# A change to a kernel

A Trainium2 kernel in raw Bass. Each change is traced through the code before it is run; then its result is given, and at the end why.

## The inputs

From the reference program:

~~~python
kernel_name = 'mk_gnn_preln_d1_gnn_r8_00ccca'
_drawn_inputs = setup_inputs
def setup_inputs(seed: int=0):
    np.random.seed(seed)
    _w = jnp.asarray
    def _rec_inputs():
        import jax
        import jax.numpy as jnp
        _gk = jax.random.key(seed)
        x = -0.0003713 + 1 * jax.random.normal(jax.random.fold_in(_gk, 1), (6250, 256), jnp.float32)
        _s = jax.random.randint(jax.random.fold_in(_gk, 2), (50000,), 0, 6250, jnp.int32)
        _d = jax.random.randint(jax.random.fold_in(_gk, 3), (50000,), 0, 6250, jnp.int32)
        _loop = jnp.arange(6250, dtype=jnp.int32)
        src = jnp.concatenate([_s, _d, _loop])
        dst = jnp.concatenate([_d, _s, _loop])
        _o = jnp.argsort(dst, stable=True)
        src = src[_o]
        dst = dst[_o]
        edge_attr_64 = -9.77346e-05 + 0.999888 * jax.random.normal(jax.random.fold_in(_gk, 12), (106250, 64), jnp.float32)
        return (x, src, dst, edge_attr_64)
    x, src, dst, edge_attr_64 = _rec_inputs()
    def _L0_gnn_setup():
        import jax, jax.numpy as jnp
        import numpy as np
        ALPHA = 0.2
        key = jax.random.key(seed)
        ks = jax.random.split(key, 6)
        N, E, F_IN, F_OUT, E_DIM = (6250, 100000, 256, 256, 64)
        h = jax.random.normal(ks[0], (N, F_IN), dtype=jnp.float32)
        e_feat = jax.random.normal(ks[1], (E, E_DIM), dtype=jnp.float32)
        W = jax.random.normal(ks[2], (F_OUT, F_IN), dtype=jnp.float32) * (1.0 / np.sqrt(F_IN))
        A = jax.random.normal(ks[3], (1, 2 * F_OUT + E_DIM), dtype=jnp.float32) * 0.05
        src = jax.random.randint(ks[4], (E,), 0, N, dtype=jnp.int32)
        dst = jax.random.randint(ks[5], (E,), 0, N, dtype=jnp.int32)
        return {'h': h, 'e_feat': e_feat, 'W': W, 'A': A, 'src': src, 'dst': dst}
    _L0_gnn_all = _L0_gnn_setup()
    _L0_gnn_in = {k: v for k, v in _L0_gnn_all.items() if k in ('W', 'A')}
    del _L0_gnn_all
    return {'x': x, 'src': src, 'dst': dst, 'edge_attr_64': edge_attr_64, 'L0_gnn_W': _L0_gnn_in['W'], 'L0_gnn_A': _L0_gnn_in['A']}
def setup_inputs(seed=0):
    import zlib
    import numpy as np
    out = dict(_drawn_inputs(seed))
    spreads = {}
    factors = {}
    for name, (base, spread) in spreads.items():
        noise = np.random.default_rng([zlib.crc32(name.encode()), seed]).standard_normal(out[name].shape)
        drawn = base * np.exp(spread * noise) if base else spread * noise
        out[name] = jnp.asarray(drawn.astype(out[name].dtype))
    for name, factor in factors.items():
        out[name] = (out[name] * factor).astype(out[name].dtype)
    return out
~~~

## The kernel

This version passes the check below. Parts that the changes do not touch are left out, as marked.

~~~python
from contextlib import ExitStack
import concourse.bass as bass
from concourse import mybir
from concourse.alu_op_type import AluOpType as ALU
ACT = mybir.ActivationFunctionType
F32 = mybir.dt.float32
BF16 = mybir.dt.bfloat16
I32 = mybir.dt.int32
I16 = mybir.dt.int16
AX = mybir.AxisListType
SLOPE = 0.2
EPS = 1e-5
# ... lines 13 to 15 left out
HALO = 64
# ... lines 17 to 19 left out
def on_row(table, index_column):
    return dict(in_=table, in_offset=bass.IndirectOffsetOnAxis(ap=index_column, axis=0), out_offset=None)
class Step:
    def __init__(self, c, i=None):
        self.c, self.i = c, i
    def times(self, m, add=0):
        rest = m * self.c + add
        if self.i is None:
            return rest
        assert rest >= 0, "a wait's value stays above zero"
        return UNROLL * m * self.i + rest
    def turns(self, n, d=0):
        rest = (self.c + d) // n
        return rest if self.i is None else UNROLL // n * self.i + rest
    def plus(self, d):
        return Step(self.c + d, self.i)
def wait(engine, semaphore, value):
    if not isinstance(value, int) or value > 0:
        engine.wait_ge(semaphore, value)
def gnn_kernel(nc, x, src, dst, edge_attr, W, A, out):
    N, F = x.shape
    E, FE = edge_attr.shape
    PN = 125
    TN, EP = N // PN, E // PN
    WN = CH = 128
    NW, NC = -(-N // WN), -(-E // CH)
    LAST_N, LAST_E = N - WN * (NW - 1), E - CH * (NC - 1)
    assert N == TN * PN and E == EP * PN and F == 256
    KF = F // 128
    ONE, S, ROW = F, F + 1, F + 2
# ... lines 50 to 58 left out
    NB = NW
    assert G * (NW - 1) < NC - 1 and NC <= G * NB - 1
    WIDE = CH + 2 * HALO
# ... lines 62 to 67 left out
    dst16_pad = nc.dram_tensor("dst16_pad", (NB * G * CH,), I16).ap()
# ... lines 69 to 71 left out
    with ExitStack() as top:
# ... lines 73 to 76 left out
        def sem(name, where=top):
            return where.enter_context(nc.semaphore(name))
        d_all = sb("d_all", [PN, TN], F32)
        d3 = sb("d3", [WN, NW + 3, 3], BF16)
        node_id = sb("node_id", [WN, NW + 3], F32)
        iota = sb("iota", [CH, 3 * WN], F32)
        src_all = sb("src_all", [CH, NB * G], I32)
        rel_all = sb("rel_all", [CH, NB * G], F32)
        flag = sb("flag", [1, 1], I32)
        ae_bc = sb("ae_bc", [CH, FE], F32)
        WT = sb("WT", [128, KF, F], F32)
# ... lines 88 to 90 left out
        dst_wide = sb("dst_wide", [G, 2, WIDE], I32)
# ... lines 92 to 98 left out
        with ExitStack() as ctx:
# ... lines 100 to 117 left out
            first_node = sb("first_node", [CH, NB, G], I32, ctx)
# ... lines 119 to 196 left out
            def steps(engine, one):
                for k in range(NS):
                    one(Step(k))
            with nc.Block() as block:
                @block.sync
                def _(sp):
# ... lines 203 to 217 left out
                    for p, n in ((0, FRONT_P), (FRONT_P, PN - 1 - FRONT_P)):
                        sp.dma_start(line[p:p + n, :], bass.AP(tensor=dst.tensor, offset=dst.offset + EP * p,
# ... lines 220 to 235 left out
                    ends = NB * G * CH - CH - E
# ... lines 237 to 244 left out
                def _(pool):
# ... lines 246 to 251 left out
                    nc.gpsimd.iota(first_node[:], pattern=[[WN, NB], [0, G]], base=0,
# ... lines 253 to 256 left out
                    nc.gpsimd.tensor_copy(node_id[:], node_i[:]).then_inc(iotas, 1)
# ... lines 258 to 289 left out
                def _(pe):
# ... lines 291 to 339 left out
                    for k in range(NS):
# ... lines 341 to 349 left out
                        one(Step(k))
# ... lines 351 to 353 left out
                def _(act):
# ... lines 355 to 360 left out
                    def relu(k, j):
# ... lines 362 to 364 left out
                        nc.scalar.activation(hs[:, NT * k.c + j, 0:F], x_all[:, bass.ds(k.times(NT, j), 1), :]
                                             .rearrange("p a f -> p (a f)"), ACT.Relu,
                                             bias=shift[:, h, j:j + 1], scale=rstd[:, h, j:j + 1]).then_inc(h_made, 1)
                    def move(k, q):
                        wait(act, h_turned, k.times(NP, q + 1))
                        nc.scalar.copy(hT[:, q].rearrange("p t f n -> p (t f n)"),
                                       turn_ps[:, q, 0:2 * KF * PN]).then_inc(hT_kept, 1)
                    def one(k):
                        for j in range(2, NT):
# ... lines 374 to 376 left out
                            if j == 3 and k.c == 0:
                                root(k.plus(1))
                        if k.c + 2 < NS:
                            root(k.plus(2))
                        if k.c + 1 < NS:
                            relu(k.plus(1), 0)
                            relu(k.plus(1), 1)
                        wait(act, dots_done, k.times(1, 1))
                        nc.scalar.copy(hs[:, NT * k.c + ON_POOL:NT * k.c + ON_POOL + ON_PE, S], dots_ps[:, :, 0]).then_inc(s_kept, 1)
                        nc.scalar.copy(d_all[:, bass.ds(k.times(NT, ON_POOL), ON_PE)], dots_ps[:, :, 1]).then_inc(dots_free, 1)
# ... lines 387 to 391 left out
                    root(Step(0))
                    act.wait_ge(hs_set, 1)
                    relu(Step(0), 0)
                    relu(Step(0), 1)
                    act.wait_ge(wt_turned, 1)
                    nc.scalar.copy(WT[:].rearrange("p a f -> p (a f)"), wt_ps[:]).then_inc(wt_kept, 1)
                    act.sem_inc(dots_free, 1)
                    def keep_src(q):
                        act.wait_ge(src_turned, q + 1)
                        nc.scalar.copy(src_all[:, 5 * RB * q:5 * RB * (q + 1)],
                                       turned_rows[0][0:CH, 0:5 * RB]).then_inc(src_kept, 1)
                    for k in range(NS):
                        if k == 3:
                            keep_src(0)
                            act.wait_ge(src_kept, 1)
                            for n in range(2):
                                nc.scalar.copy(index[:, n, :], src_all[:, G * n:G * n + G]).then_inc(index_made, 1)
                        one(Step(k))
                    keep_src(1)
                @block.vector
                def _(dve):
# ... lines 413 to 420 left out
                    def edges():
# ... lines 422 to 441 left out
                        tests = ((rel[:, 1:NB, 0], ALU.min, -1, -WN), (rel[:, 0:NW, SHARED + 1], ALU.min, -1, 0),
# ... lines 443 to 453 left out
                    def spread(k):
                        h = k.c % 2
                        total = nt[f"sum{h}"]
                        for j in range(NT):
                            if j % GRP == 0:
                                wait(dve, x_in[k.c][j // GRP], 32)
                            nc.vector.bn_stats(stats[:, j, :], x_all[:, bass.ds(k.times(NT, j), 1), :]
# ... lines 461 to 492 left out
                    nc.vector.memset(dst_wide[:, 0], -PAD_NODE).then_inc(wide_set, 1)
# ... lines 494 to 496 left out
                    nc.vector.memset(d3[:], 0.0).then_inc(d3_set, 1)
                    nc.vector.memset(rel_all[:], -float(PAD_NODE)).then_inc(rows_kept, 1)
                    spread(Step(0))
                    roots(Step(0))
# ... lines 501 to 504 left out
                    spread(Step(1))
                    roots(Step(1))
                    for k in range(NS):
                        if k + 1 == NS:
                            edges()
                        if k + 2 < NS:
                            spread(Step(k + 2))
                        for j in range(ON_DVE):
                            dot(Step(k), j)
                        if k + 2 < NS:
                            roots(Step(k + 2))
# ... lines 516 to 524 left out
def sorted_path(nc, g):
    d_all, d3, node_id, iota, ae_bc, WT, ident, uv_bc, rows, hs, late_d = (g[k] for k in (
        "d_all", "d3", "node_id", "iota", "ae_bc", "WT", "ident", "uv_bc", "rows", "hs", "late_d"))
# ... lines 528 to 530 left out
    index, dst_wide, gathered, wide_set = (g[k] for k in ("index", "dst_wide", "gathered", "wide_set"))
# ... lines 532 to 534 left out
    WN, CH, NW, NC, NB, G, F, FE, KF, ROW, S, WIDE = (g[k] for k in (
        "WN", "CH", "NW", "NC", "NB", "G", "F", "FE", "KF", "ROW", "S", "WIDE"))
# ... lines 537 to 550 left out
    def in_window(w, n):
        kb, b = chunk_list[n]
        if w.i is not None:
            return True
        if kb == -1 and b < G + 1 - drift.get(w.c, SHARED):
            return False
        if kb == 1 and b > drift.get(w.c + 1, SHARED):
            return False
        return 0 <= G * (w.c + kb) - 1 + b < NC
    def part_of(w, part):
        return [n for n in (last_parts if w.i is None and w.c == NW - 1 else parts)[part] if in_window(w, n)]
    with ExitStack() as ctx:
        def sb(name, shape, dt):
            return ctx.enter_context(nc.sbuf_tensor(name, shape, dt))
        def ps(name, shape):
            return ctx.enter_context(nc.psum_tensor(name, shape, F32))
        def sem(name):
            return ctx.enter_context(nc.semaphore(name))
        FULL = 128
        product = sb("product", [PN, 2, F], F32)
        d_rows = sb("d_rows", [NW, WN], F32)
        rest = sb("rest", [WN, 2, NW], F32)
        x_now = sb("x_now", [WN, 2, F], F32)
        ef = sb("ef", [CH, 2, G, FE], F32)
        ef_a = sb("ef_a", [CH, G, FE], F32)
        ee = sb("ee", [CH, 2, G], F32)
        r = sb("r", [CH, 2, G + 2], F32)
        dst_bc = sb("dst_bc", [128, 2, GE], I16)
        is_dst = sb("is_dst", [WN, GE + (LEFT + RIGHT) * CH], BF16)
        apart = sb("apart", [WN, GE + (LEFT + RIGHT) * CH], BF16)
        one_col = sb("one_col", [WN, 1], F32)
        d3_now = sb("d3_now", [WN, 2, 3, 3], BF16)
        id_now = sb("id_now", [WN, 2, 3], F32)
        d_dst = sb("d_dst", [CH, G], F32)
        fall = sb("fall", [G, WIDE - 1], F32)
        cut = sb("cut", [G, 2, WIDE - 1], F32)
        fwd = sb("fwd", [G, WIDE], F32)
        bwd = sb("bwd", [G, WIDE], F32)
        top = sb("top", [G, CH], F32)
        both = sb("both", [CH, 2, G], F32)
        leaky = sb("leaky", [CH, 2, G], F32)
        below = sb("below", [CH, G], F32)
        ex = sb("ex", [CH, 2, G], F32)
        rel = sb("rel", [CH, 2, G], F32)
        wts = sb("wts", [CH, PER_WINDOW, WN], F32)
        den = sb("den", [WN, 2], F32)
        agg = sb("agg", [WN, F], F32)
        aggT = sb("aggT", [128, KF, WN], F32)
        o = sb("o", [WN, 2, F], F32)
        acc = ps("acc", [WN, 2, 512])
        z_ps = ps("z_ps", [WN, F])
        turned_bank = ps("turned_bank", [128, 512])
        aggT_ps = turned_bank[:, 0:KF * WN].rearrange("p (k n) -> p k n", k=KF)
        steps_ps = turned_bank[0:G, KF * WN:KF * WN + WIDE]
        d_ps = ps("d_ps", [CH, 2, 512])
        turn_bank = ps("turn_bank", [CH, 512])
        three_ps = turn_bank[0:G, 0:3 * CH]
        wide_ps = three_ps[:, CH - HALO:2 * CH + HALO]
        top_ps = turn_bank[:, 3 * CH:3 * CH + G]
        held_ps = ps("held_ps", [CH, 512])
        ae_ps, iota_ps = held_ps[:, 0:FE], held_ps[:, FE:FE + 3 * WN]
        d_made = sem("d_made")
        d_out = sem("d_out")
        d_in = sem("d_in")
        d_turned = sem("d_turned")
        split = sem("split")
        x_now_in = [sem(f"x_now_in{h}") for h in range(2)]
        loaded = [sem(f"loaded{h}") for h in range(2)]
        prepared = sem("prepared")
        index_kept = sem("index_kept")
        d_rows_set = sem("d_rows_set")
        head_gathered = sem("head_gathered")
        slot_free = sem("slot_free")
        ef_a_made = sem("ef_a_made")
        ee_made = sem("ee_made")
        ae_kept = sem("ae_kept")
        iota_kept = sem("iota_kept")
        r_cleared = sem("r_cleared")
        r_made = sem("r_made")
        r_passed = sem("r_passed")
        wide_turned = sem("wide_turned")
# ... lines 632 to 637 stand in the diff
        d_kept = sem("d_kept")
        steps_kept = sem("steps_kept")
        d_side_kept = sem("d_side_kept")
        fall_made = sem("fall_made")
        scanned = sem("scanned")
        top_made = sem("top_made")
        top_turned = sem("top_turned")
        near_made = sem("near_made")
        both_made = sem("both_made")
        leaky_made = sem("leaky_made")
        below_made = sem("below_made")
        ex_made = sem("ex_made")
        rel_kept = sem("rel_kept")
        wts_made = sem("wts_made")
        wts_used = sem("wts_used")
        den_made = sem("den_made")
        agg_made = sem("agg_made")
        agg_turned = sem("agg_turned")
        aggT_kept = sem("aggT_kept")
        z_made = sem("z_made")
        o_made = sem("o_made")
        stored = [sem(f"stored{h}") for h in range(2)]
        pool_at = sem("pool_at")
        pe_at = sem("pe_at")
        def steps(engine, one):
            turns = (NW - 2) // UNROLL - 1
            for c in range(UNROLL):
                one(Step(c))
            with engine.Fori(0, turns) as i:
                for c in range(UNROLL):
                    one(Step(UNROLL + c, i))
            for c in range(UNROLL + UNROLL * turns, NW + 2):
                one(Step(c))
        def has(k, d, n):
            return k.i is not None or 0 <= k.c + d < n
        def is_last(k):
            return k.i is None and k.c == NB - 1
        def is_again(k):
            return k.i is None and k.c == NB
        def window_rows(w):
            if w.i is None and w.c == NW - 1:
                return ((0, LAST_N // 16 * 16), (LAST_N // 16 * 16, LAST_N % 16))
            return ((0, WN),)
        def ends(k):
            at = [GE * k - CH - HALO + CH * g for g in range(G)]
            cols = [(max(0, -a), min(WIDE, E - a)) for a in at]
            whole = [g for g in range(G) if cols[g] == (0, WIDE)]
            return [(whole[0], whole[-1] + 1, 0, WIDE)] + [
                (g, g + 1, *cols[g]) for g in range(G) if g not in whole and cols[g][0] < cols[g][1]]
        assert (NW - 1) % 2 == 0
        def loads_to(k):
            more = 0 if k.c % 2 else len(ends(0)) - 1
            if k.i is None and k.c == NW - 1:
                more += len(ends(NW - 1)) - 1 + 1
            return 16 * (3 * k.turns(2, 2) + more)
        def if_sorted(engine, body):
            bad = engine.value_load(flag[0:1, 0:1], min_val=0, max_val=1)
            with engine.If(bad == 0):
                body()
            with engine.Else():
                engine.nop()
        with nc.Block() as block:
            @block.sync
            def _(sp):
                def load(k):
                    h = k.c % 2
                    edges = k.times(GE)
                    wait(sp, prepared, k.times(1, -1))
                    if has(k, 1, NW):
                        sp.dma_start(ef[:, h], edge_attr[bass.ds(edges, GE), :].rearrange(
                            "(g p) c -> p g c", p=CH)).then_inc(loaded[h], 16)
                    else:
                        sp.dma_start(ef[:, h, 0:FULL_CHUNKS], edge_attr[edges:edges + CH * FULL_CHUNKS, :].rearrange(
                            "(g p) c -> p g c", p=CH)).then_inc(loaded[h], 16)
                        sp.dma_start(ef[0:LAST_E, h, FULL_CHUNKS], edge_attr[E - LAST_E:E, :]).then_inc(loaded[h], 16)
                    sp.dma_start(dst_bc[:, h], dst16_pad[bass.ds(edges, GE)].partition_broadcast(128)
                                 ).then_inc(loaded[h], 16)
                    if k.i is None and k.c in (0, NW - 1):
                        sp.wait_ge(wide_set, 1 if k.c == 0 else 2)
                        for g0, g1, c0, c1 in ends(k.c):
                            at = GE * k.c - CH - HALO + CH * g0 + c0
                            sp.dma_start(dst_wide[g0:g1, h, c0:c1],
                                         bass.AP(tensor=dst.tensor, offset=dst.offset + at, ap=[[CH, g1 - g0], [1, c1 - c0]])
                                         ).then_inc(loaded[h], 16)
                    else:
                        at = dst[bass.ds(k.times(GE, -CH - HALO), (G - 1) * CH + WIDE)]
                        sp.dma_start(dst_wide[:, h], bass.AP(tensor=at.tensor, offset=at.offset, ap=[[CH, G], [1, WIDE]])
                                     ).then_inc(loaded[h], 16)
                def one(k):
                    h = k.c % 2
                    if has(k, 2, NB):
                        load(k.plus(2))
                    if has(k, -1, NW):
                        w = k.plus(-1)
                        for p, n in window_rows(w):
                            sp.dma_start(x_now[p:p + n, 1 - h], x[bass.ds(w.times(WN, p), n), :]
                                         ).then_inc(x_now_in[1 - h], 16)
                    if has(k, -2, NW):
                        w = k.plus(-2)
                        wait(sp, o_made, k.times(1, -1))
                        for p, n in window_rows(w):
                            sp.dma_start(out[bass.ds(w.times(WN, p), n), :], o[p:p + n, h]).then_inc(stored[h], 16)
                def body():
                    load(Step(0))
                    load(Step(1))
# ... lines 743 to 753 left out
            def _(pool):
                def one(k):
                    s = k.c % UNROLL
                    if not has(k, 0, NW):
# ... lines 758 to 760 left out
                    pool.sem_inc(pool_at, 1)
                    for j in range(G if has(k, 1, NW) else IN_LAST):
                        done = head_gathered if is_last(k) and j < HEAD else gathered[s]
                        pool.indirect_dma_start(out=rows[:, s, j, :],
                                                **on_row(table, index[:, s, j:j + 1])).then_inc(done, 16)
                def body():
                    pool.sem_inc(slot_free, 1)
# ... lines 768 to 771 left out
            def _(pe):
                def targets(k):
                    h = k.c % 2
                    wait(pe, d3_kept, k.times(1, 1))
                    wait(pe, is_dst_made, k.times(3, 3))
                    wait(pe, d_kept, k.times(1, -1))
                    here = [b for b in range(G) if k.i is not None or G * k.c - 1 + b < NC]
                    for b in here:
# ... lines 780 to 785 left out
                        for n, (one_hot, w) in enumerate(hot):
                            mm = nc.tensor.matmul(d_ps[:, h, 3 * b:3 * b + 3], one_hot, d3_now[:, h, w, :],
                                                  start=(n == 0), stop=(n == len(hot) - 1))
                    mm.then_inc(d_summed, 1)
                def sums(w, part):
# ... lines 791 to 803 left out
                    if part == 0 and mine:
                        pe.wait_ge(wts_used, w.times(5, 0))
                        pe.sem_inc(slot_free, 1)
# ... lines 807 to 810 left out
                    for n in range(3):
                        mm = nc.tensor.transpose(three_ps[:, CH * n:CH * n + CH], r[:, h, n:n + G], ident[0:CH, 0:CH])
                    mm.then_inc(wide_turned, 1)
                def turn_top(k):
                    wait(pe, top_made, k.times(1, 1))
                    pe.sem_inc(pe_at, 1)
                    nc.tensor.transpose(top_ps, top[:], ident[0:G, 0:G]).then_inc(top_turned, 1)
                def turn_agg(k):
                    wait(pe, agg_made, k.times(1, 1))
                    wait(pe, aggT_kept, k.times(1))
                    for c in range(KF):
                        mm = nc.tensor.transpose(aggT_ps[:, c, :], agg[:, 128 * c:128 * c + 128], ident[0:WN, 0:WN])
                    mm.then_inc(agg_turned, 1)
                def outer(k):
                    wait(pe, aggT_kept, k.times(1, 1))
                    wait(pe, o_made, k.times(1))
                    for c in range(KF):
                        mm = nc.tensor.matmul(z_ps[:], aggT[:, c, :], WT[:, c, :], start=(c == 0), stop=(c == KF - 1))
                    mm.then_inc(z_made, 1)
                def last(k):
                    w = k.plus(-1)
                    wait(pe, agg_made, k.times(1, -2))
                    sums(w, 0)
                    sums(w, 1)
                    wide(k, k.c % 2)
                    turn_agg(k.plus(-2))
                    sums(w, 2)
                    turn_top(k)
                    outer(k.plus(-2))
                    sums(w, 3)
                    sums(w, 4)
                def again(k):
                    w = k.plus(-1)
                    wide(k, w.c % 2)
                    wait(pe, agg_made, k.times(1, -2))
                    sums(w, 0)
                    turn_top(k)
                    sums(w, 1)
                    turn_agg(k.plus(-2))
                    outer(k.plus(-2))
                    for part in range(HEAD_PARTS, 5):
                        sums(w, part)
                def one(k):
                    if is_last(k):
                        last(k)
                        return
                    if is_again(k):
                        again(k)
                        return
                    w = k.plus(-1)
                    if has(k, -1, NW):
                        wait(pe, agg_made, k.times(1, -2))
                        sums(w, 0)
                        sums(w, 1)
                    if has(k, -2, NW):
                        turn_agg(k.plus(-2))
                    if has(k, -1, NW):
                        sums(w, 2)
                    if has(k, -2, NW):
                        outer(k.plus(-2))
                    if has(k, 0, NB):
                        wide(k, k.c % 2)
                    if has(k, -1, NW):
                        sums(w, 3)
                    if has(k, 0, NB):
                        turn_top(k)
                    if has(k, 1, NB):
                        targets(k.plus(1))
                    if has(k, -1, NW):
                        sums(w, 4)
                def body():
                    pe.wait_ge(d_in, 32)
                    nc.tensor.transpose(z_ps[:, 0:NW], d_rows[:], ident[0:NW, 0:NW]).then_inc(d_turned, 1)
                    targets(Step(0))
                    steps(pe, one)
                if_sorted(pe, body)
            @block.scalar
            def _(act):
                def indices(k):
                    nc.scalar.copy(index[:, k.c % UNROLL, :], src_all[:, bass.ds(k.times(G), G)]).then_inc(index_kept, 1)
# ... lines 891 to 898 stand in the diff
                    for to, of, w in views:
                        nc.scalar.activation(apart[:, to], dst_bc[0:WN, h, of], ACT.Abs, scale=-1.0,
                                             bias=id_now[:, h, w:w + 1]).then_inc(apart_made, 1)
                    wait(act, d_summed, k.times(1))
                    act.wait_ge(apart_made, k.times(3, 3))
                    for to, of, w in views:
                        nc.scalar.activation(is_dst[:, to], apart[:, to], ACT.Relu, scale=-1.0,
                                             bias=one_col[:]).then_inc(is_dst_made, 1)
                def one(k):
                    h = k.c % 2
                    if has(k, 2, NW):
                        indices(k.plus(2))
                    if has(k, -2, NW):
                        wait(act, den_made, k.times(2, -2))
                        wait(act, agg_turned, k.times(1, -2))
                        nc.scalar.mul(agg[:], acc[:, h, 0:F], den[:, 1:2]).then_inc(agg_made, 1)
                        wait(act, agg_turned, k.times(1, -1))
# ... lines 916 to 951 stand in the diff
                    nc.vector.tensor_scalar(cut[:, h, :], fall[:], BIG, None, ALU.mult).then_inc(fall_made, 1)
                    if has(k, 0, NW):
# ... lines 954 to 960 stand in the diff
                    if not mine:
                        return
                    free = part if w.i is not None or w.c < NW - 1 else min(part + 1, 3)
                    wait(dve, wts_used, w.times(5, free - 5) if w.i is not None or w.c else 0)
                    for n in mine:
                        kb, b = chunk_list[n]
                        h = (w.c + kb) % 2
                        at = WN * (1 - kb)
                        ins = nc.vector.tensor_scalar(wts[:, n, :], iota_ps[:, at:at + WN], rel[:, h, b:b + 1],
                                                      ex[:, h, b:b + 1], ALU.is_equal, ALU.mult)
# ... lines 971 to 978 stand in the diff
                        dve.wait_ge(den_made, k.times(2, -3))
                        nc.vector.reciprocal(den[:, 1:2], den[:, 0:1]).then_inc(den_made, 1)
                    if has(k, 0, NB):
                        dve.wait_ge(d_summed, k.times(1, 1))
# ... lines 983 to 991 stand in the diff
                    if has(k, 0, NW) or again:
                        s = (NB - 1 if again else k.c) % UNROLL
                        if is_last(k):
                            dve.wait_ge(head_gathered, 16 * HEAD)
                        elif again:
                            dve.wait_ge(gathered[s], 16 * (G * ((NB - 1) // UNROLL) + IN_LAST - HEAD))
                        else:
                            dve.wait_ge(gathered[s], 16 * G * k.turns(UNROLL, UNROLL))
                        if not again:
                            dve.wait_ge(ee_made, k.times(1, 1))
                        b0, b1 = (0, HEAD) if is_last(k) else (HEAD, IN_LAST) if again else (0, G)
                        nc.vector.tensor_tensor(r[:, h, b0 + 2:b1 + 2], rows[0:CH, s, b0:b1, S], ee[:, h, b0:b1],
                                                ALU.add).then_inc(r_made, 1)
                        dve.wait_ge(r_made, k.times(1, 1))
                    if has(k, 0, NW):
                        nc.vector.tensor_copy(r[:, 1 - h, 0:2], r[:, h, G:G + 2]).then_inc(r_passed, 1)
                    if has(k, 0, NB) or again:
                        wait(dve, r_passed, k.times(1))
                        if not again:
                            dve.wait_ge(d_kept, k.times(1, 1))
                        nc.vector.tensor_tensor(both[:, 0, :], r[:, h, 1:G + 1], d_dst[:], ALU.add).then_inc(near_made, 1)
                        dve.wait_ge(wide_turned, k.times(1, 1))
                        nc.vector.tensor_tensor_scan(fwd[:, 1:HALO + CH], cut[:, h, 0:HALO + CH - 1],
                                                     wide_ps[:, 1:HALO + CH], -BIG, ALU.add, ALU.max)
                        nc.vector.tensor_tensor_scan(bwd[:, WIDE - 2:HALO - 1:-1], cut[:, h, WIDE - 2:HALO - 1:-1],
                                                     wide_ps[:, WIDE - 2:HALO - 1:-1], -BIG, ALU.add,
                                                     ALU.max).then_inc(scanned, 1)
                        dve.wait_ge(scanned, k.times(1, 1))
                        nc.vector.tensor_tensor(top[:], fwd[:, HALO:HALO + CH], bwd[:, HALO:HALO + CH],
                                                ALU.max).then_inc(top_made, 1)
                        dve.wait_ge(top_turned, k.times(1, 1))
                        nc.vector.tensor_tensor(both[:, 1, :], top_ps, d_dst[:], ALU.add).then_inc(both_made, 1)
                        dve.wait_ge(near_made, k.times(1, 1))
                        dve.wait_ge(both_made, k.times(1, 1))
                        nc.vector.scalar_tensor_tensor(out=leaky[:], in0=both[:], scalar=SLOPE, in1=both[:],
                                                       op0=ALU.mult, op1=ALU.max).then_inc(leaky_made, 1)
                        dve.wait_ge(leaky_made, k.times(1, 1))
                        nc.vector.tensor_tensor(below[:], leaky[:, 0], leaky[:, 1], ALU.subtract).then_inc(below_made, 1)
                        dve.wait_ge(ex_made, k.times(1, 1))
                        if not again:
                            dve.wait_ge(rel_kept, k.times(1, 1))
                    if has(k, -1, NW):
                        weights(k.plus(-1), EARLY)
                    if has(k, 0, NW):
                        for part in range(HEAD_PARTS if is_last(k) else EARLY):
                            weights(k, part)
                    if again:
                        for part in range(HEAD_PARTS, EARLY):
                            weights(k.plus(-1), part)
                        h = 1 - h
                    if has(k, -2, NW):
                        wait(dve, x_now_in[h], 16 * k.turns(2) + (0 if has(k, -1, NW) else 16))
# ... lines 1044 to 1049 stand in the diff
                    nc.vector.memset(one_col[:], 1.0).then_inc(one_set, 1)
                    nc.vector.tensor_copy(ae_ps, ae_bc[:]).then_inc(ae_kept, 1)
                    nc.vector.tensor_copy(iota_ps, iota[:]).then_inc(iota_kept, 1)
                    nc.vector.memset(d_rows[:], 0.0).then_inc(d_rows_set, 1)
                    nc.vector.memset(r[:], 0.0).then_inc(r_cleared, 1)
# ... lines 1055 to 1062 stand in the diff
                    for n, t in enumerate(late_d):
                        if n >= 2:
                            dve.wait_ge(d_made, n - 1)
                        nc.vector.tensor_tensor_reduce(product[:, n % 2, :], hs[:, t, 0:F], d_side, 1.0, 0.0,
                                                       ALU.mult, ALU.add, d_all[:, t:t + 1]).then_inc(d_made, 1)
                    dve.wait_ge(d_made, len(late_d))
                    dve.sem_inc(slot_free, UNROLL - 1)
                    dve.wait_ge(apart_made, 3)
                    edge_terms(Step(0))
                    dve.wait_ge(d_turned, 1)
                    d_ps_all = z_ps[:, 0:NW]
                    high, mid, low_part = (d3[:, 1:NW + 1, n] for n in range(3))
                    nc.vector.tensor_copy(high, d_ps_all).then_inc(split, 1)
                    dve.wait_ge(split, 1)
                    nc.vector.tensor_tensor(rest[:, 0], d_ps_all, high, ALU.subtract).then_inc(split, 1)
                    dve.wait_ge(split, 2)
                    nc.vector.tensor_copy(mid, rest[:, 0]).then_inc(split, 1)
                    dve.wait_ge(split, 3)
                    nc.vector.tensor_tensor(rest[:, 1], rest[:, 0], mid, ALU.subtract).then_inc(split, 1)
# ... lines 1082 to 1089 stand in the diff
    x, d_all, ae_bc, WT, ident, flag = (g[k] for k in ("x", "d_all", "ae_bc", "WT", "ident", "flag"))
    uv_bc, hs, late_d, table_out, NS = (g[k] for k in ("uv_bc", "hs", "late_d", "table_out", "NS"))
    table, state, src, dst, edge_attr, out = (g[k] for k in ("table", "state", "src", "dst", "edge_attr", "out"))
    S, WN, CH, NW, NC, F, FE, KF, ROW, ST, N = (g[k] for k in ("S", "PN", "PN", "TN", "EP", "F", "FE", "KF", "ROW", "ST", "N"))
    DEN, MAX, DCOL = F, F + 1, F + 2
    with ExitStack() as ctx:
        def sb(name, shape, dt):
            return ctx.enter_context(nc.sbuf_tensor(name, shape, dt))
        def ps(name, shape):
            return ctx.enter_context(nc.psum_tensor(name, shape, F32))
        def sem(name):
            return ctx.enter_context(nc.semaphore(name))
        first = sb("first", [WN, 10, ST], F32)
        later = sb("later", [CH, CH], F32)
        ones = sb("g_ones", [CH, CH], F32)
        si = sb("si", [CH, 1], I32)
        di = sb("di", [CH, 1], I32)
        ef = sb("g_ef", [CH, FE], F32)
        efj = sb("g_efj", [CH, FE], F32)
        hg = sb("hg", [CH, ROW], F32)
        sg = sb("sg", [CH, ST], F32)
        sn = sb("sn", [CH, ST], F32)
        col = sb("col", [CH, 8], F32)
        arg = sb("arg", [CH, 2], F32)
        ex = sb("g_ex", [CH, 2], F32)
        rep = sb("rep", [CH, 2, CH], F32)
        row = sb("row", [CH, 2, CH], F32)
        eq = sb("eq", [CH, CH], F32)
        m1 = sb("m1", [CH, CH], F32)
        m2 = sb("m2", [CH, CH], F32)
        wt = sb("g_wt", [CH, CH], F32)
        dup = sb("dup", [CH, CH], F32)
        so = sb("so", [CH, 1], I32)
        row_ps = ps("row_ps", [CH, 2, CH])
        sum_ps = ps("sum_ps", [CH, F + 1])
        st = sb("st", [WN, ST], F32)
        rden = sb("g_rden", [WN, 2], F32)
        agg = sb("g_agg", [WN, F], F32)
        aggT = sb("g_aggT", [128, KF, WN], F32)
        ob = sb("g_ob", [WN, F], F32)
        product = sb("g_product", [WN, 2, F], F32)
        xg = sb("xg", [WN, F], F32)
        aggT_ps = ps("g_aggT_ps", [128, KF, WN])
        z_ps = ps("g_z_ps", [WN, F])
        d_made = sem("g_d_made")
        made = sem("g_made")
        first_out = sem("g_first_out")
        loaded = sem("g_loaded")
        gathered = sem("g_gathered")
        rows_turned = sem("g_rows_turned")
        rep_made = sem("g_rep_made")
        first_ready = sem("g_first_ready")
        arg_made = sem("g_arg_made")
        ex_made = sem("g_ex_made")
        wt_made = sem("g_wt_made")
        summed = sem("g_summed")
        v = sem("g_v")
        new_state = sem("g_new_state")
        scattered = sem("g_scattered")
        state_in = sem("g_state_in")
        agg_made = sem("g_agg_made")
        agg_turned = sem("g_agg_turned")
        aggT_kept = sem("g_aggT_kept")
        z_made = sem("g_z_made")
        den_made = sem("g_den_made")
        ob_made = sem("g_ob_made")
        pool_at = sem("g_pool_at")
        stored = sem("g_stored")
        chunk_ops = 14
        def if_unsorted(engine, body):
            bad = engine.value_load(flag[0:1, 0:1], min_val=0, max_val=1)
            with engine.If(bad == 1):
                body()
            with engine.Else():
                engine.nop()
        with nc.Block() as block:
            @block.sync
            def _(sp):
                def body():
                    sp.sem_inc(first_out, 16)
                    with sp.Fori(0, 5) as b:
                        sp.wait_ge(first_ready, b + 1)
                        sp.dma_start(state.rearrange("(p t) f -> p t f", p=WN)[:, bass.ds(10 * b, 10), :],
                                     first[:]).then_inc(first_out, 16)
                    sp.wait_ge(first_out, 16 * 6)
                    def load(c):
                        sp.dma_start(si[:], src[bass.ds(CH * c, CH)].rearrange("(p a) -> p a", a=1)).then_inc(loaded, 16)
                        sp.dma_start(di[:], dst[bass.ds(CH * c, CH)].rearrange("(p a) -> p a", a=1)).then_inc(loaded, 16)
                        sp.dma_start(ef[:], edge_attr[bass.ds(CH * c, CH), :]).then_inc(loaded, 16)
# ... lines 1179 to 1182 left out
                    sp.sem_inc(stored, 16)
                    sp.sem_inc(ob_made, 1)
                    sp.wait_ge(scattered, 16 * NC)
                    with sp.Fori(0, NW) as w:
                        sp.wait_ge(ob_made, w + 1)
                        sp.dma_start(st[:], state[bass.ds(WN * w, WN), :]).then_inc(state_in, 16)
                        sp.dma_start(xg[:], x[bass.ds(WN * w, WN), :]).then_inc(state_in, 16)
                        sp.wait_ge(ob_made, w + 2)
                        sp.dma_start(out[bass.ds(WN * w, WN), :], ob[:]).then_inc(stored, 16)
# ... lines 1192 to 1194 left out
            def _(pool):
                def body():
# ... lines 1197 to 1202 left out
                    with pool.Fori(0, NC) as c:
                        pool.wait_ge(loaded, 48 * c + 48)
                        pool.sem_inc(pool_at, 1)
# ... lines 1206 to 1208 left out
                        pool.sem_inc(pool_at, 1)
                        pool.indirect_dma_start(out=state, out_offset=bass.IndirectOffsetOnAxis(ap=so[:], axis=0),
# ... lines 1211 to 1234 left out
            def _(act):
                def body():
# ... lines 1237 to 1239 left out
                    with act.Fori(0, NW) as w:
                        act.wait_ge(agg_turned, w + 1)
                        nc.scalar.copy(aggT[:].rearrange("p k n -> p (k n)"),
# ... lines 1243 to 1245 left out
            def _(dve):
                def body():
# ... lines 1248 to 1259 left out
                    with dve.Fori(0, 5) as b:
                        dve.wait_ge(first_out, 16 * b + 16)
                        nc.vector.tensor_copy(first[:, :, DCOL], d_all[:, bass.ds(10 * b, 10)]).then_inc(first_ready, 1)
                    with dve.Fori(0, NC) as c:
# ... lines 1264 to 1299 left out
                        nc.vector.sem_inc(new_state, 1)
# ... lines 1301 to 1327 left out
~~~

## The check

Each version is built for the chip and then run in the instruction-level simulator with its race detector on. The run must end, and the outputs must be finite and agree with the reference within bounds. A version can fail by a data race, a semaphore race, a deadlock, NaN or inf, wrong values, a read of memory that it has not written, or a refusal by the build. The simulator fills memory that was never written with NaN and refuses most reads of bytes that still belong to an earlier tile.

## Change 1, to the kernel above

~~~diff
--- before.py
+++ after.py
@@ -632,6 +632,7 @@
         one_set = sem("one_set")
         id_kept = sem("id_kept")
         d3_kept = sem("d3_kept")
+        d_split = sem("d_split")
         apart_made = sem("apart_made")
         is_dst_made = sem("is_dst_made")
         d_summed = sem("d_summed")
@@ -891,8 +892,11 @@
                 views = ((slice(0, GE), slice(0, GE), 1),
                          (slice(GE, GE + LEFT * CH), slice(0, LEFT * CH), 0),
                          (slice(GE + LEFT * CH, None), slice(GE - RIGHT * CH, GE), 2))
+                def d_parts(k):
+                    nc.scalar.copy(d3_now[:, k.c % 2], d3[:, bass.ds(k.times(1), 3), :]).then_inc(d3_kept, 1)
                 def one_hots(k):
                     h = k.c % 2
+                    nc.scalar.copy(id_now[:, h], node_id[:, bass.ds(k.times(1), 3)]).then_inc(id_kept, 1)
                     act.wait_ge(loaded[h], loads_to(k))
                     wait(act, is_dst_made, k.times(3))
                     wait(act, id_kept, k.times(1, 1))
@@ -916,36 +920,38 @@
                         wait(act, z_made, k.times(1, -2))
                         nc.scalar.copy(aggT[:].rearrange("p k n -> p (k n)"),
                                        turned_bank[:, 0:KF * WN]).then_inc(aggT_kept, 1)
+                    if has(k, 2, NB):
+                        nc.scalar.copy(steps_ps, dst_wide[:, 1 - h]).then_inc(steps_kept, 1)
                     if has(k, 0, NB) or is_again(k):
                         wait(act, below_made, k.times(1, 1))
                         nc.scalar.activation(ex[:, 1 - h if is_again(k) else h, :], below[:], ACT.Exp).then_inc(ex_made, 1)
                     if has(k, 2, NB):
                         one_hots(k.plus(2))
+                        d_parts(k.plus(2))
                 def body():
                     act.wait_ge(one_set, 1)
                     one_hots(Step(0))
+                    act.wait_ge(d_split, 1)
+                    d_parts(Step(0))
+                    d_parts(Step(1))
                     one_hots(Step(1))
                     steps(act, one)
                 if_sorted(act, body)
             @block.vector
             def _(dve):
-                def numbers(k):
-                    h = k.c % 2
-                    wait(dve, apart_made, k.times(3, -3))
-                    nc.vector.tensor_copy(id_now[:, h], node_id[:, bass.ds(k.times(1), 3)]).then_inc(id_kept, 1)
-                def d_parts(k):
-                    h = k.c % 2
-                    wait(dve, d_summed, k.times(1, -1))
-                    nc.vector.tensor_copy(d3_now[:, h], d3[:, bass.ds(k.times(1), 3), :]).then_inc(d3_kept, 1)
                 def edge_terms(k):
                     h = k.c % 2
                     dve.wait_ge(loaded[h], loads_to(k))
                     wait(dve, fall_made, k.times(2))
-                    nc.vector.tensor_copy(steps_ps, dst_wide[:, h]).then_inc(steps_kept, 1)
-                    dve.wait_ge(steps_kept, k.times(1, 1))
-                    nc.vector.tensor_tensor(fall[:], steps_ps[:, 0:WIDE - 1], dst_wide[:, h, 1:WIDE],
+                    in_psum = has(k, 1, NB) and (k.i is not None or k.c > 0)
+                    if in_psum:
+                        wait(dve, steps_kept, k.times(1))
+                    left = steps_ps[:, 0:WIDE - 1] if in_psum else dst_wide[:, h, 0:WIDE - 1]
+                    nc.vector.tensor_tensor(fall[:], left, dst_wide[:, h, 1:WIDE],
                                             ALU.subtract).then_inc(fall_made, 1)
                     if has(k, 0, NW):
+                        if is_last(k):
+                            dve.wait_ge(ee_made, k.times(1))
                         nc.vector.tensor_tensor(ef_a[:], ef[:, h], ae_ps.unsqueeze(1).broadcast_to([CH, G, FE]),
                                                 ALU.mult).then_inc(ef_a_made, 1)
                     dve.wait_ge(fall_made, k.times(2, 1))
@@ -954,7 +960,6 @@
                         dve.wait_ge(ef_a_made, k.times(1, 1))
                         nc.vector.tensor_reduce(ee[:, h, :], ef_a[:], AX.X, ALU.add).then_inc(ee_made, 1)
                     dve.wait_ge(fall_made, k.times(2, 2))
-                    dve.wait_ge(apart_made, k.times(3, 3))
                     dve.sem_inc(prepared, 1)
                 def weights(w, part):
                     mine = part_of(w, part)
@@ -971,8 +976,6 @@
                     ins.then_inc(wts_made, 1)
                 def one(k):
                     h = k.c % 2
-                    if has(k, 1, NB):
-                        edge_terms(k.plus(1))
                     if has(k, -2, NW):
                         dve.wait_ge(wts_used, k.times(5, -6 if has(k, -1, NW) else -7))
                         nc.vector.tensor_scalar(den[:, 0:1], acc[:, h, F:F + 1], TINY, None, ALU.max).then_inc(den_made, 1)
@@ -983,9 +986,6 @@
                         nc.vector.tensor_reduce(d_dst[:], d_ps[:, h, 0:3 * G].rearrange("p (g c) -> p g c", c=3), AX.X, ALU.add).then_inc(d_kept, 1)
                         wait(dve, wts_made, k.times(5, -2))
                         nc.vector.tensor_copy(rel[:, h, :], rel_all[:, bass.ds(k.times(G), G)]).then_inc(rel_kept, 1)
-                    if has(k, 2, NB):
-                        numbers(k.plus(2))
-                        d_parts(k.plus(2))
                     again = is_again(k)
                     if again:
                         h = 1 - h
@@ -1044,6 +1044,10 @@
                         dve.wait_ge(z_made, k.times(1, -1))
                         wait(dve, stored[h], 16 * k.turns(2, -2))
                         nc.vector.tensor_tensor(o[:, h, :], z_ps[:], x_now[:, h, :], ALU.add).then_inc(o_made, 1)
+                    if has(k, 1, NB) and not is_last(k.plus(1)):
+                        edge_terms(k.plus(1))
+                    if is_last(k.plus(2)):
+                        edge_terms(k.plus(2))
                     if k.i is None and k.c + 3 == NW - 1:
                         nc.vector.memset(dst_wide[:, 1 - h], PAD_NODE).then_inc(wide_set, 1)
                 def body():
@@ -1055,8 +1059,6 @@
                     dve.wait_ge(ae_kept, 1)
                     dve.wait_ge(iota_kept, 1)
                     dve.wait_ge(r_cleared, 1)
-                    numbers(Step(0))
-                    numbers(Step(1))
                     d_side = z_ps[0:PN, :]
                     nc.vector.tensor_copy(d_side, uv_bc[:, 1, :]).then_inc(d_side_kept, 1)
                     dve.wait_ge(d_side_kept, 1)
@@ -1082,8 +1084,7 @@
                     dve.wait_ge(split, 4)
                     nc.vector.tensor_copy(low_part, rest[:, 1]).then_inc(split, 1)
                     dve.wait_ge(split, 5)
-                    d_parts(Step(0))
-                    d_parts(Step(1))
+                    dve.sem_inc(d_split, 1)
                     steps(dve, one)
                 if_sorted(dve, body)
 def general_path(nc, g):
~~~

### Trace

1. The hunks, in order.
   - New semaphore `d_split`.
   - ACT gains `d_parts(k)` (`d3_now` from `d3`) and an `id_now` copy inside `one_hots`.
   - ACT `one(k)` gains `nc.scalar.copy(steps_ps, dst_wide[:, 1 - h])`, which writes PSUM `turned_bank` columns 256 to 511, and it gains `d_parts(k.plus(2))`. The ACT body waits on `d_split`.
   - DVE loses `numbers`, `d_parts` and its own copy to `steps_ps`. `edge_terms` takes its left operand from PSUM or SBUF, and an `ee_made` wait is added for the last step.
   - DVE loses `wait_ge(apart_made, k.times(3, 3))` before `prepared`.
   - `edge_terms(k.plus(1))` moves from the head to the tail of DVE `one(k)`; the last one is pulled to k=46. The body's `numbers` and `d_parts` calls become `sem_inc(d_split, 1)`.

2. Sizes. NW = NB = 49 and NC = 831. The assert needs 48G < 830 and 831 <= 49G-1, so G = 17. WIDE = 256. `steps_ps` is 17 partitions by 256 fp32 in `turned_bank`, beside `aggT_ps`.

3. `id_now`. `one_hots(k)` overwrites slot k%2, last read by `one_hots(k-2)`, which waited for its `apart_made`. The reader waits for `id_kept` k+1, and the copy increments it. `node_id` dates from the earlier block. Closed.

4. `d3_now`. Does `d_parts(k)` overwrite a slot that PE still reads? Slot k%2 was read by `targets(k-2)`. `one_hots(k)`, just before on ACT, has `wait(act, d_summed, k.times(1))`, which covers targets 0 to k-1. For steps 0 and 1 the slots are fresh, and `d3` is final after `split` 5 and then `d_split`. PE waits for `d3_kept` k+1. The order at the start also runs: `one_hots(0)` gives `apart_made` 3, DVE passes to `d_split`, `d_parts(0)` frees `targets(0)`, and `one_hots(1)` gets `d_summed` 1. No cycle.

5. Removed `apart_made` wait. `load(k+2)` rewrites `dst_bc[:, h]` after `prepared` k+1. Is `one_hots(k)` past its reads? For k=1 to 47, `edge_terms(k)` waits for `steps_kept` k, from an ACT copy that follows `one_hots(k)`, and `one_hots` waits for `apart_made` itself. For k=0, `dve.wait_ge(apart_made, 3)` stays in the body. For k=48 no later load exists. Closed.

6. Operands. ACT reads I32 in SBUF and writes F32 in PSUM, a legal 4-byte write. DVE subtracts with both inputs in SBUF at k=0 and k=48; both start at partition 0, so the quadrant hazard does not arise. Written before read: ACT's copy in `one(k)` reads the `dst_wide` data of step k+1, and `one_hots(k+1)` had waited for `loaded` for that step. Closed.

7. `steps_kept` counts. The copy runs for k=0 to 46, serving steps 1 to 47. `in_psum` holds for steps 1 to 47 and waits for value k: the first is 1, a middle one 20, the last 47. They match.

8. `steps_ps` as a single buffer: what stops ACT's copy in `one(k)` (for step k+1) from overwriting what `edge_terms(k)`, at the tail of DVE `one(k-1)`, still reads?
   - Middle trip, k=20. ACT first passes `wait(act, den_made, k.times(2, -2))` = 38. DVE raises it to 38 in `one(20)`, after `edge_terms(20)` at the tail of `one(19)`, which itself waited for `fall_made`. Ordered.
   - k=2: `den_made` 2, raised in DVE `one(2)`, after `edge_terms(2)`. Ordered.
   - k=0: nobody has read the buffer yet.
   - k=1: `has(1, -2, NW)` is false, since 1-2 = -1 and the step is static. The whole block with `den_made`, `agg_turned` and `z_made` is skipped. ACT does `indices(Step 3)`, which carries no wait, and then the copy for step 2. The reader to be protected is `edge_terms(1)` at the tail of DVE `one(0)`.

9. Does an earlier ACT wait order it? In `one(0)` after its first copy, ACT waits for `below_made` 1, which DVE raises in the middle of `one(0)`, ahead of the tail. Then comes `one_hots(2)`.
   - `loaded[0]` for step 2: SP's `load(2)` waits for `prepared` 1, raised by `edge_terms(0)`.
   - `is_dst_made` 6, `id_kept` 3 and `apart_made` 9 are ACT's own.
   - `d_summed` 2: `targets(1)` on PE follows `turn_top(0)`, which needs `top_made` 1; its `d_kept` wait is value 0, and `d3_kept` and `is_dst_made` are ACT's.
   - `d_parts(2)` has no wait.

   None of these descends from `fall_made` 3 or `prepared` 2. After `below_made` 1, DVE still waits for `ex_made`, forms `weights(0, part)` for the early parts, and only then subtracts from `steps_ps`.

   So the subtract of step 1, `nc.vector.tensor_tensor(fall[:], left, ...)`, and ACT's copy of step 2 touch the same bytes of the same bank with nothing between them. `steps_kept` orders the first copy before the read, but nothing orders the read before the second copy. In the old code DVE did both accesses, so DVE's `fall_made` waits covered this. The PSUM page of the Trainium skill also calls a ScalarE write beside a VectorE read in one bank and quadrant a collision.

10. PE in the same bank. `turn_agg` of `one(k+1)` waits for `agg_made`, after `den_made` of DVE `one(k+1)`, which follows `edge_terms(k+1)` and its `steps_kept` wait. ACT's copy in `one(k)` comes after `agg_turned` k-1. So PE and the steps accesses stay apart.

11. The tail move. At k=45, `edge_terms(46)` precedes the `PAD_NODE` memset of slot 0, and its `fall_made` waits cover the reads. At k=46, `edge_terms(47)` and then `edge_terms(48)` run. `load(48)` needs `prepared` 47 and `wide_set` 2, both given by the end of `one(45)`. `cut[:, 0]` was scanned at k=46 and `scanned` was waited for; `ee[:, 0]` was consumed under `r_made` 47; `ef_a` is guarded by `ee_made` 48. No deadlock is seen.

12. Weighing. Every count matches and no cycle forms. The open place is the second steps copy, at k=1, where the guard that serves all later trips lies inside a block that is skipped. The missing edge exists on any schedule. Stale or mixed values in `fall` would be a consequence that depends on timing, so it ranks lower. The forecast is an unordered ACT write against a DVE read of `steps_ps`, met in the first iterations.

Verdict before the run: it fails with a data race (chance of passing: 7 in 100).

### Result

The version failed with a data race.

~~~text
PsumBankConflict: PSUM bank conflict (core 0): Activation WRITE(turned_bank) and the earlier DVE READ(turned_bank) both use PSUM bank 3, partitions 0-31, and nothing orders them: the earlier instruction is DVE instruction #283 and engine Activation is only synchronized with DVE instructions through #266.
Prior Instruction I-3520 : DVE TensorTensor wait:S[steps_kept]>=1 out=[dt.float32@fall_set:[[255, 17], [1, 255]]] in=[dt.float32@turned_bank_set+256:[[512, 17], [1, 255]], dt.int32@dst_wide_set+257:[[512, 17], [1, 255]]] op=AluOpType.subtract  update:S[fall_made]++1
Current Instruction I-2981 : ACT TensorCopy out=[dt.float32@turned_bank_set+256:[[512, 17], [1, 256]]] in=[dt.int32@dst_wide_set:[[512, 17], [1, 256]]]  update:S[steps_kept]++1
~~~

## Trying a fix

Steps 8 and 9 found it: DVE instruction #283 (I-3520), waiting for `steps_kept` 1, is the step 1 subtract in `edge_terms`. ACT's I-2981 is the step 2 copy, issued at k=1 with DVE known only through #266. The copy needs a wait for that subtract's `fall_made`.

~~~diff
--- before.py
+++ after.py
@@ -922,4 +922,5 @@
                                        turned_bank[:, 0:KF * WN]).then_inc(aggT_kept, 1)
                     if has(k, 2, NB):
+                        wait(act, fall_made, k.times(2, 1))
                         nc.scalar.copy(steps_ps, dst_wide[:, 1 - h]).then_inc(steps_kept, 1)
                     if has(k, 0, NB) or is_again(k):
~~~

`edge_terms(k)` raises `fall_made` to 2k+1 with its subtract, so the wait orders that read before the next copy; at k=1 the value is 3. DVE reaches the subtract with `steps_kept` k from the previous ACT trip, so no cycle forms. The later increments follow DVE's own `fall_made` waits, so the count should not race. The remaining risk is another fault hidden behind the first, in the tail move or the last steps. Chance of passing: 86 in 100.

The patched version passed the check.

The run confirms that the added wait leaves no unordered pair that the check reports, and no deadlock; the patched version was not run on a chip. The patch cures the fault. At k=0 and from k=2 on, `d_split` and `den_made` already gave this order, so only k=1 gains an edge: there ACT's copy now waits for the subtract at the tail of DVE's `one(0)`. A wait for `prepared` k+1 there would also do, though it comes later.

## Why change 1 failed

In the passing kernel DVE both wrote and read `steps_ps`, and `wait(dve, fall_made, k.times(2))` preceded each copy after step 0's. The rule is in the Trainium skill's PSUM page: two engines on one bank and quadrant must be ordered. That page says a collision is not arbitrated and spoils data, and the copy could also replace step 1's values. A run on the chip could give wrong results; none was made.

The trace in hindsight. Step 9 decided it, on top of step 8's finding that the `den_made` guard is absent at k=1; both hold. Recounted: 38 `den_made` at k=20, 3 `fall_made` after step 1's subtract, copies for k=0 to 46. The result settles the doubt over early ACT waits: none of them carried the missing edge. The patched version, with one wait added, passed the check with the moves of steps 4, 5, 10 and 11 in place, though no run tested those hunks alone. The number of early `weights` parts is not printed, but nothing rests on it.

To carry over. When a write to a single buffer moves from the engine that reads it to another engine, find for each trip, the first static ones included, the wait or chain of waits that orders the next write behind the previous read. Here the guard sat inside a `has(k, -2, NW)` block that the first two trips skip.
